# A change to a kernel

A Trainium2 kernel in raw Bass. Each change is traced through the code before it is run; then its result is given, and at the end why.

## The inputs

From the reference program:

~~~python
kernel_name = 'mk_xattn_ffn_d2_seqx_r8_d1ad93'
~~~

The reference program's inputs, by name, type and shape:

~~~text
x: float32 [4, 256, 256]
ctx_1024: float32 [4, 256, 128]
mask_BxS2_bf1: bool [4, 256]
L0_xattn_in_proj_w: float32 [256, 128]
L0_xattn_conv_w: float32 [256, 4]
L0_xattn_conv_b: float32 [256]
L0_xattn_x_proj_w: float32 [40, 256]
L0_xattn_dt_proj_w: float32 [256, 8]
L0_xattn_dt_proj_b: float32 [256]
L0_xattn_A_log: float32 [256, 16]
L0_xattn_D: float32 [256]
L0_ffn_gate_w: float32 [32, 256]
L0_ffn_w_gate_proj: float32 [32, 96, 256]
L0_ffn_w_up_proj: float32 [32, 96, 256]
L0_ffn_w_down_proj: float32 [32, 256, 96]
L1_xattn_Wq: float32 [256, 2048]
L1_xattn_Wk: float32 [128, 1024]
L1_xattn_Wv: float32 [128, 1024]
L1_xattn_Wo: float32 [2048, 256]
L1_ffn_centroids: float32 [16, 256]
L1_ffn_gate_bias: float32 [16]
L1_ffn_wg_s: float32 [256, 256]
L1_ffn_wu_s: float32 [256, 256]
L1_ffn_wd_s: float32 [256, 256]
L1_ffn_wg: float32 [16, 256, 128]
L1_ffn_wu: float32 [16, 256, 128]
L1_ffn_wd: float32 [16, 128, 256]
~~~

## The kernel

This version passes the check below. Parts that the changes do not touch are left out, as marked.

~~~python
from contextlib import ExitStack
import concourse.bass as bass
from concourse import mybir
F32 = mybir.dt.float32
F32R = mybir.dt.float32r
U8 = mybir.dt.uint8
ALU = mybir.AluOpType
ACT = mybir.ActivationFunctionType
AX_X = mybir.AxisListType.X
P = 128
BATCHES, SEQ, WIDTH = 4, 256, 256
TOKENS = BATCHES * SEQ
CHUNKS = TOKENS // P
HALVES = 2
HT = TOKENS // HALVES
HC = CHUNKS // HALVES
HB = BATCHES // HALVES
WH = WIDTH // P
# ... lines 19 to 22 left out
E1, I1, TOP1 = 16, 128, 2
# ... lines 24 to 28 left out
HEADS, KV_HEADS, HD = 16, 8, 128
GROUP = HEADS // KV_HEADS
# ... lines 31 to 47 left out
BLOCKS = HT * TOP1 // P + E1 - 1
PAIRS = (BLOCKS + 1) // 2
ROUNDS = HALVES * PAIRS
# ... lines 51 to 59 left out
        self.engine, self.sem, self.passed = engine, sem, {}
    def wait_ge(self, name, count):
        if count > self.passed.get(name, 0):
            self.engine.wait_ge(self.sem(name), count)
            self.passed[name] = count
# ... lines 65 to 76 left out
def build(nc, x, ctx_t, key_mask, in_proj_t, ssm_small, x_proj_t, dt_proj_t, gate_t, centroids_t, gate_bias,
          ffn0_w, attn_proj_w, attn_out_w, ffn1_w, out):
    stack = ExitStack()
    with stack:
        sem = Signals(nc, stack)
        top, region_of = [(nc.sbuf_base + 63) // 64 * 64], {}
        def place(name, shape, dtype=F32):
            size = 1
            for n in shape[1:]:
                size *= n
            size *= 1 if dtype == U8 else 4
            t = nc.alloc_sbuf_tensor_at(name, shape, dtype, offset=top[0])
            region_of[name] = top[0]
            top[0] += (size + 31) // 32 * 32
            return t
# ... lines 92 to 94 left out
        x_tok = place("x_tok", [P, CHUNKS, WIDTH])
# ... lines 96 to 114 left out
        x_norm = place("x_norm", [P, HC, WIDTH])
# ... lines 116 to 119 left out
        logits = place("logits", [P, HC, E0])
# ... lines 121 to 124 left out
        route_t = place("route_t", [E0, HT])
# ... lines 126 to 131 left out
        top[0] = region_of["hidden0_hi"]
        fold_raw = [place(f"fold_raw{i}", [P, PIECE + WO_PIECE]) for i in range(2)]
        assert top[0] <= region_of["route_bc0"]
        top[0] = region_of["route_bc0"]
        fold_t = [place(f"fold_t{i}", [P, PIECE]) for i in range(2)]
        assert top[0] <= end
        top[0] = region_of["w2_hi"]
        fold_sb = [place(f"fold_sb{i}", [P, 2 * WO_PIECE]) for i in range(2)]
        assert top[0] <= region_of["gated0"]
        top[0] = region_of["gated0"]
# ... lines 142 to 144 left out
        top[0] = region_of["hidden2_lo"]
# ... lines 146 to 155 left out
        top[0] = end
# ... lines 157 to 169 left out
        for i, parts in enumerate((("u_sb", "delta"), ("delta_u", "z_gate"))):
            pair = []
# ... lines 172 to 176 left out
        top[0] = shared_region
        ctx_hi = place("ctx_hi", [P, TOKENS], F32R)
        ctx_lo = place("ctx_lo", [P, TOKENS], F32R)
        mask_bias = place("mask_bias", [P, BATCHES, SEQ])
# ... lines 181 to 188 left out
        attention_end = top[0]
        top[0] = region_of["gated0"]
        q_split = [split_pair(f"q_t{i}", [P, HT]) for i in range(4)]
        assert top[0] <= shared_region
        top[0] = (nc.sbuf_usable_end - 4 * E1 * PIECE) // 32 * 32
        assert top[0] >= attention_end
        experts = place("experts", [P, E1 * 3, WIDTH])
        experts_end = top[0]
        top[0] = region_of["xt_whole"]
# ... lines 198 to 203 left out
        weight_of = [place(f"weight_of{h}", [P, TOP1, HC]) for h in range(HALVES)]
        ends = place("ends", [P, TOP1 + 1, HC])
        slot_of_token = [place(f"slot_of_token{h}", [P, TOP1, HC], I32) for h in range(HALVES)]
        blocks_of = place("blocks_of", [P, E1])
        base_of = place("base_of", [P, E1])
        numbers = place("numbers", [P, BLOCKS])
        compared = place("compared", [P, 8, E1])
# ... lines 211 to 225 stand in the diff
        bank = [banks[:, i, :] for i in range(8)]
        decay_bank = [banks[:, 2 + EH * i:2 + EH * (i + 1), :] for i in range(2)]
        bc_dram = nc.dram_tensor("bc_scratch", (2 * DS, TOKENS), F32).ap()
        fold_dram = nc.dram_tensor("fold_scratch", (KV_HEADS, P, 2 * WO_PIECE), F32).ap()
        route_dram = [nc.dram_tensor(f"route_scratch{h}", (E0, HT), F32).ap() for h in range(HALVES)]
        slots_dram = [nc.dram_tensor(f"slots_scratch{h}", (BLOCKS * P, WIDTH), F32).ap() for h in range(HALVES)]
# ... lines 232 to 241 left out
        GROUPS, HEAD_UNITS = len(groups), len(heads)
        units0 = [(c, h) for h in range(HALVES) for c in range(FFN0_CHUNKS)]
        units1 = [(c, h) for h in range(HALVES) for c in range(SHARED_CHUNKS)]
        U0, U1 = len(units0), len(units1)
        units = [(0, c, h) for c, h in units0] + [(1, c, h) for c, h in units1]
        routed = [layer == 0 for layer, c, _ in units]
# ... lines 248 to 292 left out
        def half_and_pair(r):
            return divmod(r, PAIRS)
        def blocks_in(r):
            return min(2, BLOCKS - 2 * (r % PAIRS))
        def rows_of(dram, r):
# ... lines 298 to 304 stand in the diff
            return min(u for u, (n, _, h) in enumerate(units) if (n, h) == (layer, half))
        def ffn0_segments(c):
# ... lines 307 to 321 left out
        def half_of(k):
            return k % 2
# ... lines 324 to 351 left out
        def _(e):
            at = Waits(e, sem)
            held, misc_taken = {}, [0]
            def take(b, freed):
                if b in held:
                    at.wait_ge(*held[b])
                held[b] = freed
                return bank[b]
            def misc(key, freed, ring=(0, 1)):
                b = bank_of[key] = ring[misc_taken[0] % 2]
                misc_taken[0] += 1
                return take(b, freed)
# ... lines 364 to 420 left out
                last.then_inc(sem("acc_turn"), 1)
            def turn_x(k, w, ring=(0, 1)):
                at.wait_ge("x_norm", k - 1)
                ps = misc(("xt", k, w), ("xt_lo", 2 * (k - 2) + w + 1), ring)
                for j in range(HC):
                    last = e.transpose(ps[:, j * P:(j + 1) * P], x_norm[:, j, w * P:(w + 1) * P], identity[:, :])
                last.then_inc(sem("x_turn"), 1)
            def route_logits_whole():
                at.wait_ge("xt_whole", WH)
                at.wait_ge("ld_late", 64)
                ps = misc(("logits", 0), ("route_t", 1), (2, 3))
# ... lines 432 to 443 stand in the diff
                last.then_inc(sem("logits"), 1)
            def turn_logits(k, ring=(0, 1)):
                r = router_of(k)
                n = E0 if r < 2 else E1
                at.wait_ge("route_t", r + 1)
                freed = ("logits_kept", r + 1) if r < 2 else ("affinity", r - 1)
                ps = misc(("logits_t", r), freed, ring)
                for j in range(HC):
                    last = e.transpose(ps[:, j * n:(j + 1) * n], route_t[0:n, j * P:(j + 1) * P], identity[0:n, 0:n])
                last.then_inc(sem("logits_turn"), 1)
            def turn_route(k, ring=(0, 1)):
                r = router_of(k)
                n = E0 if r < 2 else E1
                at.wait_ge("route_w", r + 1)
                ps = misc(("route", r), ("route_rows", r + 1), ring)
                for j in range(HC):
                    last = e.transpose(ps[0:n, j * P:(j + 1) * P], route_w[:, j, 0:n], identity[:, :])
                last.then_inc(sem("route_turn"), 1)
            def gate_up_whole(u):
                w = w_whole[u % WHOLE_SLOTS]
                at.wait_ge(f"ld_whole{u % WHOLE_SLOTS}", 16 * (u // WHOLE_SLOTS + 1))
                at.wait_ge("xt_whole", WH)
# ... lines 466 to 472 left out
            def down_whole(u):
# ... lines 474 to 481 left out
                last.then_inc(sem("down"), 1)
            def gate_up(u):
# ... lines 484 to 498 left out
            def down(u):
# ... lines 500 to 508 left out
                for w in range(WH):
                    b = acc_banks(k)[w]
                    ps = take(b, (f"acc_copy{w}", k - 3)) if first else bank[b]
                    cut = slice(2 * WIDTH + w * P, 2 * WIDTH + (w + 1) * P)
                    last = product3(e, ps[:, :], hi[:, cut], lo[:, cut], s_hi[:, :], s_lo[:, :], first, final)
                last.then_inc(sem("down"), 1)
            def spread_route(u):
                at.wait_ge("route_rows", 1)
                at.wait_ge("consts", 7)
# ... lines 518 to 528 stand in the diff
                    e.matmul(ps[:, j * E1:HC * E1], every[:, :], flat[:, 0:(HC - j) * E1], start=False, stop=False)
                for j in range(HC):
                    last = e.matmul(ps[:, HC * E1:(HC + 1) * E1], every[:, :], sel[:, j, :], start=False,
                                    stop=j == HC - 1)
                last.then_inc(sem("places"), 1)
            def transition(k, step, ring=(0, 1)):
# ... lines 535 to 550 stand in the diff
                at.wait_ge(f"ld_fold{g % 2}", 32 * (g // 2 + 1))
                for k, (b, n) in enumerate(zip(fold_banks(2 * g), (4, 2))):
                    ps = take(b, ("fold_t", 2 * g + k + 1))
# ... lines 554 to 629 left out
            def project(g, q):
                if g >= GROUPS:
                    return
                half, kv = groups[g]
                at.wait_ge("w_lo", nth_split(proj_piece[g]))
                hi, lo = w_split[split_slot[proj_piece[g]]]
                at.wait_ge("xt_lo", xt_turned(4 + half))
                ps = misc(("q", g, q), ("q_lo", GROUP * g + q + 1))
                for w in range(WH):
                    cut = slice((q * WH + w) * CTX, (q * WH + w + 1) * CTX)
                    last = product3(e, ps[:, :], hi[:, cut], lo[:, cut], xt_hi[half][:, w, :],
                                    xt_lo[half][:, w, :], w == 0, w == WH - 1)
                last.then_inc(sem("q"), 1)
            def scores(i):
# ... lines 644 to 654 left out
                last.then_inc(sem("scores"), 1)
            def turn_probs(i):
                at.wait_ge("normed", i + 1)
                ps = take(6, ("probs_t_lo", i + 1))
                for s in range(2):
                    for r in range(2):
                        last = e.transpose(ps[:, s * SEQ + r * P:s * SEQ + (r + 1) * P],
                                           probs[i % 3][:, r, s * P:(s + 1) * P], identity[:, :])
                last.then_inc(sem("probs_turn"), 1)
            def head_output(i):
                half, kv, q, b = heads[i]
                g, j = i // (GROUP * HB), i // HB
                at.wait_ge("ctx_tok_lo", HALVES)
                at.wait_ge("probs_t_lo", i + 1)
                p_hi, p_lo = probs_t[i % 2]
                ps = take(7, ("head_lo", j + 1)) if b == 0 else bank[7]
                for s in range(2):
                    t = (half * HB + b) * (SEQ // P) + s
                    last = product3(e, ps[:, b * SEQ:(b + 1) * SEQ], ctx_tok_hi[:, t, :], ctx_tok_lo[:, t, :],
                                    p_hi[:, s, :], p_lo[:, s, :], s == 0, s == 1)
                last.then_inc(sem("head"), 1)
            def project_out(i):
# ... lines 677 to 684 left out
                first, final = (kv, q) == (0, 0), (kv, q) == (KV_HEADS - 1, GROUP - 1)
                for w in range(WH):
                    ps = take(2 + w, (f"acc_copy{w}", 6 + half - 3)) if first else bank[2 + w]
# ... lines 688 to 712 stand in the diff
                    return
                h, pair = half_and_pair(r)
                at.wait_ge("expert_of", h + 1)
                for j in range(blocks_in(r)):
                    expert[r, j] = e.value_load(expert_of[h][0:1, 2 * pair + j:2 * pair + j + 1],
                                                min_val=0, max_val=E1 - 1)
            def turn_slots(r):
                if r >= ROUNDS:
# ... lines 721 to 727 stand in the diff
                                           slots_in[r % 3][:, j, w * P:(w + 1) * P], identity[:, :])
                last.then_inc(sem("slots_turn"), 1)
            def gate_up_slots(r):
                at.wait_ge("ld_experts", 16 * E1)
                at.wait_ge("slots_t", r + 1)
                ps = take(4 + r % 2, ("slots_hid", r + 1))
                for j in range(blocks_in(r)):
                    for w in range(WH):
                        last = e.matmul(ps[:, j * WIDTH:(j + 1) * WIDTH].rearrange("p (k i) -> p k i", k=2),
                                        slots_t[r % 2][:, w, j * P:(j + 1) * P],
                                        experts[:, bass.ds(expert[r, j] * 3, 2), w * P:(w + 1) * P],
                                        start=w == 0, stop=w == WH - 1)
                last.then_inc(sem("slots_gate_up"), 1)
            def turn_hid(r):
                if not 0 <= r < ROUNDS:
                    return
                at.wait_ge("slots_hid", r + 1)
# ... lines 745 to 747 left out
                last.then_inc(sem("hid_turn"), 1)
            def down_slots(r):
                if not 0 <= r < ROUNDS:
                    return
                at.wait_ge("hid_t", r + 1)
                ps = take(2 + r % 2, ("slots_out", r + 1))
                for j in range(blocks_in(r)):
                    last = e.matmul(ps[:, j * WIDTH:(j + 1) * WIDTH], hid_t[r % 2][:, j * P:(j + 1) * P],
# ... lines 756 to 788 stand in the diff
            transition(9, 2, (4, 5))
        @block.scalar
        def _(e):
            at = Waits(e, sem)
            def copy(out, source, name):
                e.activation(out, source, ACT.Copy).then_inc(sem(name), 1)
# ... lines 795 to 898 left out
                last.then_inc(sem("x_norm"), 1)
# ... lines 900 to 913 left out
            def activate_gate(u):
                at.wait_ge("gate", u + 1)
                if u >= 2:
                    at.wait_ge("mul", muls[u - 2])
                    at.wait_ge("hid", u - 1)
                e.activation(gated[u % 2][:, :], bank[4 + 2 * (u % 2)][:, :], ACT.Silu).then_inc(sem("silu"), 1)
            def round_hidden(u):
                if whole(u):
                    return
                at.wait_ge("hid", u + 1)
                at.wait_ge("down", u - 2)
                copy(hidden_split[u % 3][0][:, :], bank[5 + 2 * (u % 2)][:, :], "hid_hi")
# ... lines 926 to 1016 left out
            def round_projected(g, q):
                if g < GROUPS:
                    j = GROUP * g + q
                    at.wait_ge("q", j + 1)
                    at.wait_ge("scores", HB * (j - 3))
# ... lines 1022 to 1026 left out
            def round_head(i):
                if heads[i][3] == HB - 1:
# ... lines 1029 to 1031 left out
                    copy(head_out[j % 2][0][:, :], bank[7][:, :], "head_hi")
            def soften(i):
                at.wait_ge("masked", 2 * i + 2)
                at.wait_ge("probs_turn", i - 2)
                for r in range(2):
# ... lines 1037 to 1042 stand in the diff
            for i in range(HEAD_UNITS + 4):
                if 0 <= i - 2 < HEAD_UNITS:
                    round_probs(i - 2)
                if i < HEAD_UNITS:
# ... lines 1047 to 1049 left out
                if i < HEAD_UNITS and i % HB == 0:
                    round_projected(i // (GROUP * HB) + 1, i // HB % GROUP)
                if i in split_in_attention:
                    round_weights(split_in_attention[i])
                if 3 <= i <= 8:
# ... lines 1055 to 1095 stand in the diff
            at = Waits(e, sem)
            own = Chain(at, "vector_chain")
# ... lines 1098 to 1117 left out
            def find_variance(h):
                own.settle()
                for j in range(HC):
                    own.step(e.bn_aggr(mean_var[h][:, j, :], stats[h][:, j, :]))
                own.settle()
                e.tensor_scalar(rstd[h][:, :], mean_var[h][:, :, 1], LN_EPS, None, ALU.add).then_inc(sem("var"), 1)
            def normalise_x(k):
# ... lines 1125 to 1128 left out
                if k == 7:
                    at.wait_ge("scattered0", 16 * TOP1 * HC)
# ... lines 1131 to 1133 left out
                last.then_inc(sem("x_norm"), 1)
            def find_x_shift(k):
                h = half_of(k)
                at.wait_ge("rstd", k + 1)
                at.wait_ge("x_norm", k - 2)
                e.scalar_tensor_tensor(out=x_shift[:, :], in0=mean_var[h][:, :, 0], scalar=-1.0, in1=rstd[h][:, :],
                                       op0=ALU.mult, op1=ALU.mult).then_inc(sem("shift"), 1)
            def find_z_shift(h):
                at.wait_ge("rstd", h + 1)
                e.scalar_tensor_tensor(out=z_shift[:, h * HC:(h + 1) * HC], in0=mean_var[h][:, :, 0], scalar=-1.0,
                                       in1=rstd[h][:, :], op0=ALU.mult, op1=ALU.mult).then_inc(sem("shift"), 1)
# ... lines 1145 to 1270 left out
            def count_blocks(k):
# ... lines 1272 to 1285 left out
                e.scalar_tensor_tensor(out=place_of[:, :, :], in0=base_of[:, :].unsqueeze(1).broadcast_to([P, HC, E1]),
                                       scalar=float(P), in1=ps[:, 0:HC * E1].rearrange("p (j n) -> p j n", j=HC),
                                       op0=ALU.mult, op1=ALU.add).then_inc(sem("base"), 1)
                at.wait_ge("base", r - 1)
# ... lines 1290 to 1292 left out
            def find_slots(k):
# ... lines 1294 to 1299 left out
                e.tensor_scalar(slot_of_token[h][:, :, :], ends[:, 0:TOP1, :], -1.0, None,
                                ALU.add).then_inc(sem("slot_of"), 1)
            def find_expert_of(k):
# ... lines 1303 to 1312 left out
                e.tensor_scalar(expert_of[h][:, :], begun[:, :], -1.0, None, ALU.add).then_inc(sem("expert_of"), 1)
            def find_weights(k):
                h = half_of(k)
                own.settle()
                at.wait_ge("route_w", router_of(k) + 1)
                for m in range(TOP1):
                    own.step(e.tensor_tensor(chosen[:, :, :], place_of[:, :, :],
                                             ends[:, m, :].unsqueeze(2).broadcast_to([P, HC, E1]), ALU.is_equal))
                    own.settle()
                    own.step(e.tensor_tensor(chosen[:, :, :], chosen[:, :, :], route_w[:, :, 0:E1], ALU.mult))
                    own.settle()
                    own.step(e.tensor_reduce(weight_of[h][:, m, :], chosen[:, :, :], AX_X, ALU.add))
                    own.settle()
            def move_route(k):
# ... lines 1327 to 1329 left out
                e.tensor_copy(route_t[0:n, :], bank[bank_of["route", r]][0:n, :]).then_inc(sem("route_rows"), 1)
            def copy_acc(k):
                at.wait_ge(*finished(k))
                at.wait_ge("acc_turn", 2 * (k - 4))
                e.tensor_copy(acc_sb[:, 1, :], bank[acc_banks(k)[1]][:, :]).then_inc(sem("acc_copy1"), 1)
            def add_acc(k, pair):
                at.wait_ge("acc_turn", 2 * (k - 4) + pair + 1)
                add_to_x(half_of(k) * HC + 2 * pair, bank_of["acc", k, pair], "added", 2 * (k - 4) + pair + 1)
                if k < 8:
                    for l in range(2):
                        chunk_stats(half_of(k), 2 * pair + l)
            def transition(k, step):
# ... lines 1342 to 1358 left out
                if step == 12:
                    count_blocks(k)
# ... lines 1361 to 1367 stand in the diff
                g, h = gated[u % 2][:, :], bank[5 + 2 * (u % 2)][:, :]
                if whole(u):
                    e.tensor_tensor(h, g, h, ALU.mult).then_inc(sem("mul"), 1)
# ... lines 1371 to 1375 left out
                    at.wait_ge("down", u - 2)
                    e.tensor_tensor(hidden_whole[u % 3][:, :], h, route_bc[route_slot[u]][:, :],
                                    ALU.mult).then_inc(sem("hid"), 1)
                elif routed[u]:
                    e.tensor_tensor(h, g, h, ALU.mult).then_inc(sem("mul"), 1)
                    at.wait_ge("mul", muls[u])
                    at.wait_ge(f"ld_route{route_slot[u]}", route_landed[u])
                    e.tensor_tensor(h, h, route_bc[route_slot[u]][:, :], ALU.mult).then_inc(sem("hid"), 1)
                else:
                    e.scalar_tensor_tensor(out=h, in0=g, scalar=SHARED_RATIO, in1=h, op0=ALU.mult,
                                           op1=ALU.mult).then_inc(sem("hid"), 1)
            def rest_hidden(u):
                if whole(u):
                    return
                hi, lo = hidden_split[u % 3]
                at.wait_ge("hid_hi", nth_pair(u))
                split_rest(lo[:, :], bank[5 + 2 * (u % 2)][:, :], hi[:, :], "hid_lo")
# ... lines 1393 to 1401 left out
            e.tensor_scalar(decay[:, :, :], decay[:, :, :], -1.0, None, ALU.mult).then_inc(sem("decay_neg"), 1)
            at.wait_ge("conv", 2 * HALVES)
# ... lines 1404 to 1438 left out
            for u in range(U0):
# ... lines 1440 to 1446 left out
                if u == U0 - 8:
                    at.wait_ge("ld_late", 64)
                    e.tensor_scalar(mask_bias[:, :, :], mask_u8[:, :, :], 1.0, -MASKED, ALU.subtract,
                                    ALU.mult).then_inc(sem("mask_bias"), 1)
                    e.tensor_reduce(any_valid[:, :], mask_u8[:, :, :], AX_X, ALU.max).then_inc(sem("mask_bias"), 1)
# ... lines 1452 to 1482 left out
            def mask_scores(i):
                half, kv, q, b = heads[i]
                at.wait_ge("scores", i + 1)
                at.wait_ge("mask_bias", 1)
# ... lines 1487 to 1495 left out
            def rest_head(i):
                if heads[i][3] == HB - 1:
                    j = i // HB
# ... lines 1499 to 1504 stand in the diff
            for i in range(HEAD_UNITS + 4):
                if i < HEAD_UNITS:
                    mask_scores(i)
                if 0 <= i - 2 < HEAD_UNITS:
# ... lines 1509 to 1511 left out
                if 0 <= i - 3 < HEAD_UNITS:
                    rest_head(i - 3)
                if i < HEAD_UNITS and i % HB == 0:
                    rest_projected(i // (GROUP * HB) + 1, i // HB % GROUP)
                if 3 <= i <= 8:
# ... lines 1517 to 1592 stand in the diff
            own = Chain(at, "gpsimd_chain")
            def scale_norm(h, count):
# ... lines 1595 to 1626 left out
            def scan_drive(h, n):
# ... lines 1628 to 1633 left out
                e.tensor_tensor(drive[i % 2][:, :, :], delta_u[:, h, :, :],
                                b_rows[i % 3][:, :].unsqueeze(1).broadcast_to([P, EH, HT]),
                                ALU.mult).then_inc(sem("drive"), 1)
# ... lines 1637 to 1646 left out
            def make_sort_consts():
# ... lines 1648 to 1652 left out
                e.affine_select(out=earlier[:, :], in_=earlier[:, :], compare_op=ALU.is_ge, fill=0.0, base=-1,
# ... lines 1654 to 1668 stand in the diff
                at.wait_ge("routed", h * HC * TOP1)
                for m in range(TOP1):
                    for j in range(HC):
                        e.indirect_dma_start(
                            back[m * HC + j][:, :], None, outs_dram[h],
                            bass.IndirectOffsetOnAxis(slot_of_token[h][:, m, j:j + 1], 0)
                        ).then_inc(sem(f"back{m}"), 16)
            for u in range(U0):
# ... lines 1677 to 1683 left out
                if u == U0 - 8:
                    at.wait_ge("ctx_hi", 1)
# ... lines 1686 to 1689 left out
            def normalise(i):
                half, kv, q, b = heads[i]
                t = half * HB + b
                at.wait_ge("mask_bias", 2)
# ... lines 1694 to 1697 left out
                e.tensor_tensor(probs[i % 3][:, :, :], probs[i % 3][:, :, :],
                                row_scale[i % 3][:, :].unsqueeze(2).broadcast_to([P, 2, SEQ]),
                                ALU.mult).then_inc(sem("normed"), 1)
            for i in range(HEAD_UNITS + 4):
                if i < HEAD_UNITS:
# ... lines 1703 to 1705 left out
                if i == 5:
# ... lines 1707 to 1716 stand in the diff
        def _(e):
            at = Waits(e, sem)
            def load(dst, src, name):
                e.dma_start(dst, src).then_inc(sem(name), 16)
            def fetch(p):
                if p >= PIECES:
                    return
                if p < WHOLE:
                    at.wait_ge("down", p - WHOLE_SLOTS + 1)
# ... lines 1726 to 1752 left out
            def store_route(k):
                r = router_of(k)
                at.wait_ge("route_rows", r + 1)
                e.dma_start(route_dram[half_of(k)], route_t[0:E0, :]).then_inc(sem("route_stored"), 16)
# ... lines 1757 to 1780 left out
            def store_out(k, pair):
                t = half_of(k) * HC + 2 * pair
                at.wait_ge("added", 2 * (k - 4) + pair + 1)
                at.wait_ge("routed", (k - 8) * TOP1 * HC + HC + 2 * pair + 2)
                e.dma_start(out_dram[:, t:t + 2, :], x_tok[:, t:t + 2, :]).then_inc(sem("out_stored"), 16)
# ... lines 1786 to 1845 left out
            def clear_slots(h):
                at.wait_ge("sort_consts", 1)
                e.dma_start(slots_dram[h].rearrange("(b p) w -> p b w", p=P),
                            nothing[:, :].unsqueeze(1).broadcast_to([P, BLOCKS, WIDTH])).then_inc(sem("cleared"), 16)
            def load_expert(x):
                at.wait_ge("y_added", 2 * HALVES)
                load(experts[:, 3 * x:3 * x + 3, :].rearrange("p k n -> p (k n)"), ffn1_w[SHARED_CHUNKS + x], "ld_experts")
# ... lines 1853 to 1859 stand in the diff
            def store_slots(r):
                if not 0 <= r < ROUNDS:
                    return
                at.wait_ge("slots_out", r + 1)
                e.dma_start(rows_of(outs_dram, r),
                            slots_out[r % 3][:, 0:blocks_in(r), :]).then_inc(sem(f"outs_stored{r % 3}"), 16)
# ... lines 1866 to 1873 left out
                    load_expert(EXPERT_LOADS[i])
# ... lines 1875 to 1886 stand in the diff
            at.wait_ge("route_stored", 16 * HALVES)
# ... lines 1888 to 1937 left out
~~~

## The check

Each version is built for the chip and then run in the instruction-level simulator with its race detector on. The run must end, and the outputs must be finite and agree with the reference within bounds. A version can fail by a data race, a semaphore race, a deadlock, NaN or inf, wrong values, a read of memory that it has not written, or a refusal by the build. The simulator fills memory that was never written with NaN and refuses most reads of bytes that still belong to an earlier tile. The race detector takes semaphore waits and drains, with what follows from them, as order. Queue order serves between TensorE's matmuls and transposes, except in the row-tile case below; on another engine it does not order a compute instruction's write after an earlier compute instruction's read, whatever the distance. It also counts as data races, when nothing orders them, two engines on one PSUM bank and 32-partition quadrant, reads included; two matmuls from different row tiles of one tiling mode into one bank and quadrant; and two Pool instructions in which different Q7 cores both read or both write the same 16 partitions, the cores being counted from each operand's start partition. A wait on an engine's compute instruction covers its earlier compute instructions. Most reads of SBUF or PSUM bytes last written under another tensor's name are refused, padding included.

## Change 1, to the kernel above

~~~diff
--- before.py
+++ after.py
@@ -211,15 +211,19 @@
         begun = place("begun", [P, BLOCKS])
         expert_of = [place(f"expert_of{h}", [P, BLOCKS], I32) for h in range(HALVES)]
         assert top[0] <= region_of["acc_sb"]
-        top[0] = region_of["mask_bias"]
+        top[0] = attention_end
         slots_in = [place(f"slots_in{i}", [P, 2, WIDTH]) for i in range(3)]
-        slots_t = [place(f"slots_t{i}", [P, WH, 2 * P]) for i in range(2)]
+        assert top[0] <= region_of["experts"]
+        top[0] = region_of["ctx_hi"]
         slots_gate = [place(f"slots_gate{i}", [P, 2, I1]) for i in range(2)]
         slots_hid = [place(f"slots_hid{i}", [P, 2, I1]) for i in range(2)]
         hid_t = [place(f"hid_t{i}", [P, 2 * P]) for i in range(2)]
+        assert top[0] <= region_of["mask_bias"]
+        top[0] = region_of["mask_bias"]
+        slots_t = [place(f"slots_t{i}", [P, WH, 2 * P]) for i in range(2)]
         slots_out = [place(f"slots_out{i}", [P, 2, WIDTH]) for i in range(3)]
         back = [place(f"back{i}", [P, WIDTH]) for i in range(TOP1 * HC)]
-        assert top[0] <= region_of["experts"]
+        assert top[0] <= attention_end
         top[0] = max(attention_end, experts_end)
         assert max(scan_end, top[0]) <= nc.sbuf_usable_end, (scan_end, top[0], nc.sbuf_usable_end)
         banks = stack.enter_context(nc.psum_tensor("bank", [P, 8, 512], F32))
@@ -298,7 +302,6 @@
             h, pair = half_and_pair(r)
             n = blocks_in(r)
             return dram[h][2 * pair * P:(2 * pair + n) * P, :].rearrange("(j p) w -> p j w", p=P)
-        GATHER_AFTER = {PAIRS + 3: 0, ROUNDS + 2: 1}
         def last_of(layer, half):
             return max(u for u, (n, _, h) in enumerate(units) if (n, h) == (layer, half))
         def first_of(layer, half):
@@ -432,12 +435,12 @@
                 for w in range(WH):
                     last = e.matmul(ps[0:E0, :], gate_raw[:, w, :], xt_whole[:, w, :], start=w == 0, stop=w == WH - 1)
                 last.then_inc(sem("logits"), 1)
-            def route_logits(k):
+            def route_logits(k, ring=(0, 1)):
                 r, half = router_of(k), half_of(k)
                 n, w_hi, w_lo = (E0, gate_hi, gate_lo) if r < 2 else (E1, cent_hi, cent_lo)
                 at.wait_ge("xt_lo", xt_turned(k))
                 at.wait_ge("gates_split", 4)
-                ps = misc(("logits", r), ("route_t", r + 1))
+                ps = misc(("logits", r), ("route_t", r + 1), ring)
                 for w in range(WH):
                     last = product3(e, ps[0:n, :], w_hi[:, w, :], w_lo[:, w, :], xt_hi[half][:, w, :],
                                     xt_lo[half][:, w, :], w == 0, w == WH - 1)
@@ -518,11 +521,11 @@
                 ps = take(2 + u, ("early_route", u + 1))
                 e.matmul(ps[:, :], route_pick[:, u * P:(u + 1) * P], route_t[:, :],
                          start=True, stop=True).then_inc(sem("spread"), 1)
-            def count_earlier(k):
+            def count_earlier(k, ring=(0, 1)):
                 r = router_of(k)
                 at.wait_ge("sel", r - 1)
                 at.wait_ge("sort_consts", 5)
-                ps = misc(("places", r), ("base", r - 1))
+                ps = misc(("places", r), ("base", r - 1), ring)
                 flat = sel[:, :, :].rearrange("p j n -> p (j n)")
                 e.matmul(ps[:, 0:HC * E1], earlier[:, :], flat, start=True, stop=False)
                 for j in range(1, HC):
@@ -535,16 +538,16 @@
                 if step in (1, 2):
                     turn_acc(k, step - 1, ring)
                 if step in (5, 6):
-                    turn_x(k, step - 5)
+                    turn_x(k, step - 5, ring)
                 if step == 7:
-                    route_logits(k)
+                    route_logits(k, ring)
                 if step == 8:
-                    turn_logits(k)
+                    turn_logits(k, ring)
                 if step == 11:
                     if router_of(k) < 2:
-                        turn_route(k)
+                        turn_route(k, ring)
                     else:
-                        count_earlier(k)
+                        count_earlier(k, ring)
             def fold_turn(g):
                 raw = fold_raw[g % 2]
                 at.wait_ge("consts", 3)
@@ -688,25 +691,6 @@
                     cut = slice(q * WIDTH + w * P, q * WIDTH + (w + 1) * P)
                     last = product3(e, ps[:, :], hi[:, cut], lo[:, cut], h_hi[:, :], h_lo[:, :], first, final)
                 last.then_inc(sem("out"), 1)
-            for q in range(GROUP):
-                project(0, q)
-            for i in range(HEAD_UNITS + 4):
-                if i < HEAD_UNITS:
-                    scores(i)
-                if 0 <= i - 2 < HEAD_UNITS:
-                    turn_probs(i - 2)
-                if 0 <= i - 3 < HEAD_UNITS:
-                    head_output(i - 3)
-                if 0 <= i - 4 < HEAD_UNITS:
-                    project_out(i - 4)
-                if i < HEAD_UNITS and i % HB == 0:
-                    project(i // (GROUP * HB) + 1, i // HB % GROUP)
-                if 3 <= i <= 8:
-                    transition(5, i - 2, (2, 3))
-                if HEAD_UNITS // 2 + 3 <= i < HEAD_UNITS // 2 + 15:
-                    transition(6, i - HEAD_UNITS // 2 - 3)
-                if i == HEAD_UNITS:
-                    gate_up(U0)
             expert = {}
             def find_experts(r):
                 if r >= ROUNDS:
@@ -721,7 +705,7 @@
                     return
                 n = blocks_in(r)
                 at.wait_ge(f"ld_slots{r % 3}", 16 * (r // 3 + 1))
-                ps = take(6, ("slots_t", r + 1))
+                ps = take(0, ("slots_t", r + 1))
                 for j in range(n):
                     for w in range(WH):
                         last = e.transpose(ps[:, (w * 2 + j) * P:(w * 2 + j + 1) * P],
@@ -756,33 +740,56 @@
                                     experts[:, bass.ds(expert[r, j] * 3 + 2, 1), :].rearrange("p a n -> p (a n)"),
                                     start=True, stop=True)
                 last.then_inc(sem("slots_down"), 1)
-            gate_up(U0 + 1)
-            transition(7, 1)
-            down(U0)
-            transition(7, 2)
-            find_experts(0)
-            turn_slots(0)
-            down(U0 + 1)
-            for r in range(ROUNDS + 2):
+            for q in range(GROUP):
+                project(0, q)
+            for i in range(HEAD_UNITS + 4):
+                if i < HEAD_UNITS:
+                    scores(i)
+                if 0 <= i - 2 < HEAD_UNITS:
+                    turn_probs(i - 2)
+                if 0 <= i - 3 < HEAD_UNITS:
+                    head_output(i - 3)
+                if 0 <= i - 4 < HEAD_UNITS:
+                    project_out(i - 4)
+                if i < HEAD_UNITS and i % HB == 0:
+                    project(i // (GROUP * HB) + 1, i // HB % GROUP)
+                if 3 <= i <= 8:
+                    transition(5, i - 2, (2, 3) if i <= 4 else (0, 1))
+                if HEAD_UNITS // 2 + 3 <= i < HEAD_UNITS // 2 + 15:
+                    transition(6, i - HEAD_UNITS // 2 - 3)
+                if i == HEAD_UNITS:
+                    find_experts(0)
+                    turn_slots(0)
+                if i == HEAD_UNITS + 1:
+                    find_experts(1)
+                    gate_up_slots(0)
+                    turn_slots(1)
+            routing = (1, 6)
+            for r in range(1, ROUNDS + 2):
                 find_experts(r + 1)
                 turn_slots(r + 1)
                 if r < ROUNDS:
                     gate_up_slots(r)
                 turn_hid(r - 1)
-                if r == ROUNDS:
-                    gate_up(U0 + 2)
-                if r == ROUNDS + 1:
-                    gate_up(U0 + 3)
+                if r >= ROUNDS:
+                    gate_up(U0 + r - ROUNDS)
                 down_slots(r - 2)
                 if r == 1:
-                    transition(7, 5)
-                    transition(7, 6)
-                if r in (2, 3):
-                    transition(7, r + 5)
-                if r == 5:
-                    transition(7, 11)
-                if r in (6, 7):
-                    transition(8, r - 5)
+                    transition(7, 1, routing)
+                    transition(7, 2, routing)
+                if r == 2:
+                    transition(7, 5, routing)
+                    transition(7, 6, routing)
+                if r in (3, 4):
+                    transition(7, r + 4, routing)
+                if r == 6:
+                    transition(7, 11, routing)
+            down(U0)
+            gate_up(U0 + 2)
+            down(U0 + 1)
+            gate_up(U0 + 3)
+            transition(8, 1, (2, 3))
+            transition(8, 2, (2, 3))
             down(U0 + 2)
             down(U0 + 3)
             transition(9, 1, (4, 5))
@@ -1037,6 +1044,22 @@
                     last = e.activation(probs[i % 3][:, r, :], scores_sb[i % 2][:, r, :], ACT.Exp, scale=-1.0,
                                         bias=row_min[i % 2][:, r:r + 1], accum_out=row_sum[i % 3][:, r:r + 1])
                 last.then_inc(sem("exp"), 1)
+            def copy_slots(r):
+                if r >= ROUNDS:
+                    return
+                at.wait_ge("slots_turn", r + 1)
+                at.wait_ge("slots_gate_up", r - 1)
+                n = blocks_in(r) * P
+                copy(slots_t[r % 2][:, :, 0:n], bank[0][:, :].rearrange("p (w s) -> p w s", w=WH)[:, :, 0:n], "slots_t")
+            def activate_slots(r):
+                if r >= ROUNDS:
+                    return
+                at.wait_ge("slots_gate_up", r + 1)
+                at.wait_ge("slots_hid", r - 1)
+                n = blocks_in(r)
+                e.activation(slots_gate[r % 2][:, 0:n, :],
+                             bank[4 + r % 2][:, :].rearrange("p (j k i) -> p j k i", j=2, k=2)[:, 0:n, 0, :],
+                             ACT.Silu).then_inc(sem("slots_silu"), 1)
             copy_acc(5)
             for q in range(GROUP):
                 round_projected(0, q)
@@ -1055,41 +1078,28 @@
                     transition(5, i - 2)
                 if HEAD_UNITS // 2 + 3 <= i < HEAD_UNITS // 2 + 15:
                     transition(6, i - HEAD_UNITS // 2 - 3)
-            def copy_slots(r):
-                if r >= ROUNDS:
-                    return
-                at.wait_ge("slots_turn", r + 1)
-                at.wait_ge("slots_gate_up", r - 1)
-                n = blocks_in(r) * P
-                copy(slots_t[r % 2][:, :, 0:n], bank[6][:, :].rearrange("p (w s) -> p w s", w=WH)[:, :, 0:n], "slots_t")
-            def activate_slots(r):
-                if r >= ROUNDS:
-                    return
-                at.wait_ge("slots_gate_up", r + 1)
-                at.wait_ge("slots_hid", r - 1)
-                n = blocks_in(r)
-                e.activation(slots_gate[r % 2][:, 0:n, :],
-                             bank[4 + r % 2][:, :].rearrange("p (j k i) -> p j k i", j=2, k=2)[:, 0:n, 0, :],
-                             ACT.Silu).then_inc(sem("slots_silu"), 1)
+                if i == HEAD_UNITS:
+                    copy_slots(0)
+                if i == HEAD_UNITS + 1:
+                    activate_slots(0)
+                    copy_slots(1)
             copy_acc(7)
-            activate_gate(U0)
-            round_hidden(U0)
-            activate_gate(U0 + 1)
-            round_hidden(U0 + 1)
-            copy_slots(0)
-            for r in range(ROUNDS + 2):
+            for r in range(1, ROUNDS + 2):
                 copy_slots(r + 1)
                 activate_slots(r)
-                if r == 0:
-                    transition(8, 0)
-                if r == 1:
+                if r == 2:
                     transition(7, 5)
                     transition(7, 6)
-                if r in (2, 3):
-                    transition(7, r + 5)
+                if r in (3, 4):
+                    transition(7, r + 4)
                 if r >= ROUNDS:
-                    activate_gate(U0 + 2 + r - ROUNDS)
-                    round_hidden(U0 + 2 + r - ROUNDS)
+                    activate_gate(U0 + r - ROUNDS)
+                    round_hidden(U0 + r - ROUNDS)
+            activate_gate(U0 + 2)
+            transition(8, 0)
+            round_hidden(U0 + 2)
+            activate_gate(U0 + 3)
+            round_hidden(U0 + 3)
             transition(9, 0)
         @block.vector
         def _(e):
@@ -1361,7 +1371,6 @@
                     find_slots(k)
                 if step == 13:
                     find_expert_of(k)
-                    find_weights(k)
             def multiply_hidden(u):
                 at.wait_ge("silu", u + 1)
                 at.wait_ge("up", u + 1)
@@ -1499,6 +1508,40 @@
                     hi, lo = head_out[j % 2]
                     at.wait_ge("head_hi", j + 1)
                     split_rest(lo[:, :], bank[7][:, :], hi[:, :], "head_lo")
+            def multiply_slots(r):
+                if r >= ROUNDS:
+                    return
+                n = blocks_in(r)
+                at.wait_ge("slots_silu", r + 1)
+                at.wait_ge("hid_turn", r - 1)
+                e.tensor_tensor(slots_hid[r % 2][:, 0:n, :], slots_gate[r % 2][:, 0:n, :],
+                                bank[4 + r % 2][:, :].rearrange("p (j k i) -> p j k i", j=2, k=2)[:, 0:n, 1, :],
+                                ALU.mult).then_inc(sem("slots_hid"), 1)
+            def copy_hid(r):
+                if not 0 <= r < ROUNDS:
+                    return
+                n = blocks_in(r) * P
+                at.wait_ge("hid_turn", r + 1)
+                at.wait_ge("slots_down", r - 1)
+                e.tensor_copy(hid_t[r % 2][:, 0:n], bank[7][:, 0:n]).then_inc(sem("hid_t"), 1)
+            def keep_slots(r):
+                if not 0 <= r < ROUNDS:
+                    return
+                n = blocks_in(r)
+                at.wait_ge("slots_down", r + 1)
+                at.wait_ge(f"outs_stored{r % 3}", 16 * (r // 3))
+                e.tensor_copy(slots_out[r % 3][:, 0:n, :].rearrange("p j w -> p (j w)"),
+                              bank[2 + r % 2][:, 0:n * WIDTH]).then_inc(sem("slots_out"), 1)
+            def add_routed(h):
+                for m in range(TOP1):
+                    at.wait_ge(f"back{m}", 16 * HC * (h + 1))
+                    for j in range(HC):
+                        i = m * HC + j
+                        if m > 0:
+                            at.wait_ge("routed", h * HC * TOP1 + j + 1)
+                        e.scalar_tensor_tensor(out=x_tok[:, h * HC + j, :], in0=back[i][:, :],
+                                               scalar=weight_of[h][:, m, j:j + 1], in1=x_tok[:, h * HC + j, :],
+                                               op0=ALU.mult, op1=ALU.add).then_inc(sem("routed"), 1)
             copy_acc(5)
             for q in range(GROUP):
                 rest_projected(0, q)
@@ -1517,76 +1560,49 @@
                     transition(5, i - 2)
                 if HEAD_UNITS // 2 + 3 <= i < HEAD_UNITS // 2 + 17:
                     transition(6, i - HEAD_UNITS // 2 - 3)
-            def multiply_slots(r):
-                if r >= ROUNDS:
-                    return
-                n = blocks_in(r)
-                at.wait_ge("slots_silu", r + 1)
-                at.wait_ge("hid_turn", r - 1)
-                e.tensor_tensor(slots_hid[r % 2][:, 0:n, :], slots_gate[r % 2][:, 0:n, :],
-                                bank[4 + r % 2][:, :].rearrange("p (j k i) -> p j k i", j=2, k=2)[:, 0:n, 1, :],
-                                ALU.mult).then_inc(sem("slots_hid"), 1)
-            def copy_hid(r):
-                if not 0 <= r < ROUNDS:
-                    return
-                n = blocks_in(r) * P
-                at.wait_ge("hid_turn", r + 1)
-                at.wait_ge("slots_down", r - 1)
-                e.tensor_copy(hid_t[r % 2][:, 0:n], bank[7][:, 0:n]).then_inc(sem("hid_t"), 1)
-            def keep_slots(r):
-                if not 0 <= r < ROUNDS:
-                    return
-                n = blocks_in(r)
-                at.wait_ge("slots_down", r + 1)
-                at.wait_ge(f"outs_stored{r % 3}", 16 * (r // 3))
-                e.tensor_copy(slots_out[r % 3][:, 0:n, :].rearrange("p j w -> p (j w)"),
-                              bank[2 + r % 2][:, 0:n * WIDTH]).then_inc(sem("slots_out"), 1)
-            def add_routed(h):
-                for m in range(TOP1):
-                    at.wait_ge(f"back{m}", 16 * HC * (h + 1))
-                    for j in range(HC):
-                        i = m * HC + j
-                        if m > 0:
-                            at.wait_ge("routed", h * HC * TOP1 + j + 1)
-                        e.scalar_tensor_tensor(out=x_tok[:, h * HC + j, :], in0=back[i][:, :],
-                                               scalar=weight_of[h][:, m, j:j + 1], in1=x_tok[:, h * HC + j, :],
-                                               op0=ALU.mult, op1=ALU.add).then_inc(sem("routed"), 1)
+                if i == HEAD_UNITS // 2 + 18:
+                    find_weights(6)
+                if i == HEAD_UNITS + 2:
+                    multiply_slots(0)
             copy_acc(7)
-            multiply_hidden(U0)
-            add_acc(7, 0)
-            rest_hidden(U0)
-            multiply_hidden(U0 + 1)
-            add_acc(7, 1)
-            rest_hidden(U0 + 1)
-            find_variance(half_of(7))
-            for r in range(ROUNDS + 2):
+            for r in range(1, ROUNDS + 2):
                 multiply_slots(r)
                 copy_hid(r - 1)
-                if r == 0:
-                    transition(8, 0)
+                if r == 1:
+                    transition(7, 1)
+                    transition(7, 2)
+                    transition(7, 3)
+                if r == 2:
                     transition(7, 4)
                 keep_slots(r - 2)
-                if r == 1:
+                if r == 2:
                     transition(7, 5)
                     transition(7, 6)
-                if r == 4:
+                if r == 5:
                     transition(7, 9)
                     transition(7, 10)
-                if r == 5:
+                if r == 6:
                     transition(7, 12)
-                if r in (6, 7):
-                    transition(8, r - 5)
                 if r == 8:
                     transition(7, 13)
+                if r == 10:
+                    find_weights(7)
                 if r == PAIRS + 7:
                     add_routed(0)
                 if r >= ROUNDS:
-                    multiply_hidden(U0 + 2 + r - ROUNDS)
-                    rest_hidden(U0 + 2 + r - ROUNDS)
+                    multiply_hidden(U0 + r - ROUNDS)
+                    rest_hidden(U0 + r - ROUNDS)
+            multiply_hidden(U0 + 2)
+            transition(8, 0)
+            rest_hidden(U0 + 2)
+            multiply_hidden(U0 + 3)
+            rest_hidden(U0 + 3)
+            transition(8, 1)
+            transition(8, 2)
             transition(9, 0)
+            add_routed(1)
             transition(9, 1)
             transition(9, 2)
-            add_routed(1)
         @block.gpsimd
         def _(e):
             at = Waits(e, sem)
@@ -1654,15 +1670,13 @@
                                 pattern=[[1, P]], channel_multiplier=-1).then_inc(sem("sort_consts"), 1)
                 e.iota(numbers[:, :], pattern=[[1, BLOCKS]], base=1, channel_multiplier=0,
                        allow_small_or_imprecise_dtypes=True).then_inc(sem("sort_consts"), 1)
-            def scatter_x(h):
+            def scatter_x(h, i):
+                m, j = divmod(i, HC)
                 at.wait_ge("x_norm", 5 + h)
                 at.wait_ge("slot_of", h + 1)
                 at.wait_ge("cleared", 16 * HALVES)
-                for m in range(TOP1):
-                    for j in range(HC):
-                        e.indirect_dma_start(
-                            slots_dram[h], bass.IndirectOffsetOnAxis(slot_of_token[h][:, m, j:j + 1], 0),
-                            x_norm[:, j, :], None).then_inc(sem(f"scattered{h}"), 16)
+                e.indirect_dma_start(slots_dram[h], bass.IndirectOffsetOnAxis(slot_of_token[h][:, m, j:j + 1], 0),
+                                     x_norm[:, j, :], None).then_inc(sem(f"scattered{h}"), 16)
             def gather_outs(h):
                 for i in range(3):
                     at.wait_ge(f"outs_stored{i}", 16 * (((h + 1) * PAIRS - i + 2) // 3))
@@ -1707,10 +1721,11 @@
                     scale_norm(1, 6)
                 if i == HEAD_UNITS // 2 + 6:
                     scale_norm(0, 7)
-                if i == HEAD_UNITS // 2 + 17:
-                    scatter_x(0)
+                if 0 <= i - HEAD_UNITS // 2 - 17 < TOP1 * HC:
+                    scatter_x(0, i - HEAD_UNITS // 2 - 17)
             scale_norm(1, 8)
-            scatter_x(1)
+            for i in range(TOP1 * HC):
+                scatter_x(1, i)
             gather_outs(0)
             gather_outs(1)
         @block.sync
@@ -1853,7 +1868,6 @@
             def load_slots(r):
                 if r >= ROUNDS:
                     return
-                at.wait_ge("out", HEADS * HALVES)
                 at.wait_ge(f"scattered{r // PAIRS}", 16 * TOP1 * HC)
                 at.wait_ge("slots_turn", r - 2)
                 load(slots_in[r % 3][:, 0:blocks_in(r), :], rows_of(slots_dram, r), f"ld_slots{r % 3}")
@@ -1875,12 +1889,11 @@
             for r in range(3):
                 load_slots(r)
             for r in range(ROUNDS + 2):
+                load_slots(r + 3)
                 store_slots(r - 2)
-                load_slots(r + 3)
-                if r in (PAIRS + 9, PAIRS + 10):
-                    store_out(8, r - PAIRS - 9)
-            for pair in range(HC // 2):
-                store_out(9, pair)
+            for k in (8, 9):
+                for pair in range(HC // 2):
+                    store_out(k, pair)
             at.wait_ge("bc_stored", 16 * HALVES)
             for i in range(2):
                 at.wait_ge(f"fold_stored{i}", 16 * KV_HEADS // 2)
~~~

### Trace

1. The hunks in order.
- Placement: `slots_in` moves to `attention_end`. `slots_gate`, `slots_hid` and `hid_t` move to `ctx_hi`. `slots_t`, `slots_out` and `back` start at `mask_bias`.
- `GATHER_AFTER` goes.
- TensorE helpers: `ring` reaches `turn_x`, `route_logits`, `turn_logits`, `turn_route` and `count_earlier`. `turn_slots` takes bank 0 instead of 6.
- TensorE order: rounds 0 and 1 start inside the attention tail. Transition 7 runs in rounds 1 to 6 on ring (1, 6). The shared FFN units and transition 8 come after the rounds.
- ScalarE: matching moves, with `copy_slots` reading bank 0.
- VectorE: `find_weights` leaves step 13, transition 7 and the shared units shift, transition 8 comes late, and `add_routed(1)` moves ahead of `transition(9, 1)`.
- GpSimd: scatters are issued one per trip.
- Sync: the `out` wait leaves `load_slots`, load precedes store, and output stores come last.

2. Sizes: HC=4, TOP1=2, HEAD_UNITS = 2·8·2·2 = 64, BLOCKS = 8+15 = 23, PAIRS=12, ROUNDS=24. At `ctx_hi`: 2048+2048+2048 = 6144 bytes, against 8192 for `ctx_hi` and `ctx_lo`. From `mask_bias`: 4096+6144+8192 = 18432 bytes, and `slots_in` needs 6144. Lines 181 to 188 are left out, so those two limits cannot be formed.

3. Can the first slot writes overtake attention reads? `copy_slots(0)` writes `slots_t[0]` over `mask_bias` at ScalarE i=64. `soften(63)` has waited `masked` ≥ 128, after VectorE's masking of head 63, if it sits in the i<64 part as its argument suggests. `slots_gate[0]` is written after `slots_gate_up` ≥ 1, and that TensorE instruction follows `scores(63)`, whatever that reads. `slots_out[0]` waits for `slots_down` ≥ 1, after `head_output(63)` and `project_out(63)`. The early load of `slots_in` touches only bytes beyond `attention_end`.

4. Banks. `turn_slots(0)` takes bank 0 through `held`, so it waits for the last misc user; `turn_slots(1)` waits `slots_t` ≥ 1, supplied at ScalarE i=64. From r=1 the routing ring is (1, 6), rounds use 0, 2 to 5 and 7, so rounds and routing share none. Bank 6 is held by `probs_t_lo`, which `take` awaits. At r=24 `gate_up(U0)` takes banks 4 and 5, held by `slots_hid`; at r=25 the next unit's bank 7 is held by `hid_t` 24, which VectorE gives at r=24.

5. Round waits. Sync at r=0 loads slot 3 after `slots_turn` ≥ 1. At r=9 it loads 12 and waits `scattered1`, which needs `slot_of` ≥ 2 from VectorE r=6. That needs `count_earlier(7)` at TensorE r=6, whose `turn_slots(7)` needs load 7, issued at sync r=4. By r=8 sync has stored rounds up to 6, and VectorE r=6 needs only `outs_stored1` ≥ 16 for `keep_slots(4)`. No cycle. `find_experts(12)` at TensorE r=11 needs step 13 of VectorE r=8; also met. The last trips, r=24 and 25, load nothing.

6. Does `transition(8, 0)` between `activate_gate(U0 + 2)` and `round_hidden(U0 + 2)` block? `units1` has `h` outermost. With two shared chunks, as four units imply, U0 and U0+1 finish half 0. The copy waits for `down(U0 + 1)`, which TensorE issues before `gate_up(U0 + 3)` and which needs no later ScalarE work. No cycle.

7. `find_weights(6)` at i=50 reads `place_of` and `ends` before transition 7 rewrites them at r=6. `find_weights(7)` at r=10 follows steps 12 and 13. Both end in `own.settle()`, ahead of the `weight_of` readers. `normalise_x(7)` still waits `scattered0` ≥ 128 before rewriting `x_norm`.

8. `x_tok`, half 0: `add_routed(0)` now runs at r=19, before `add_acc(8, ·)`. What orders the later read and write? `add_acc` waits `acc_turn` ≥ 9. That TensorE transpose needs the copies of accumulator 8, and VectorE's own `acc_copy1` comes after `add_routed(0)` in its stream. A wait on an engine's compute instruction covers its earlier compute instructions, so this pair is ordered by the round trip VectorE → TensorE → VectorE.

9. `x_tok`, half 1: the new order is `transition(9, 0)`, `add_routed(1)`, `transition(9, 1)`. Here `acc_copy1` is incremented before `add_routed(1)`, so the same round trip does not cover it. In `add_routed(1)`, m=0 gives `routed` 9 to 12 for chunks 4 to 7. For m=1 the waits are `routed` ≥ 9, 10, 11, 12. The m=1 instructions on chunks 4 and 5 raise it to 13 and 14, and nothing on VectorE waits for those.

10. Next, `add_acc(9, 0)` runs `at.wait_ge("acc_turn", 11)` and then `add_to_x(4, ...)`, updating chunks 4 and 5. `acc_turn` 11 comes from `turn_acc(9, 0)`, after `down(U0 + 3)` and the copies of accumulator 9. None depends on m=1 of `add_routed(1)`. Each m=1 instruction has `in1=x_tok[...]` and `out=x_tok[...]`; the add then writes the same bytes. VectorE queue order does not order a write after an earlier read in this check. The Trainium skill (VectorE: DVE Perf Modes) also says the drain does not make a same-engine read after write safe.

11. Could `add_to_x` hide a wait? Its body is left out. It receives the name and the count its own increment reaches, and `chunk_stats` follows at once, which suits a wait after the add. That explains the old order, where `add_routed(1)` followed the add. It gives nothing for `routed`, and the printed call passes no such count. For pair 1, chunks 6 and 7 have the same gap unless the wait on `added` 11 covers them: it does, since that instruction stands later in the VectorE stream. Pair 0 remains. The store waits `routed` ≥ 14 and `added`, which orders sync only.

12. Weighing: no printed deadlock or bank clash was found, and two space limits rest on unseen lines. The remaining fault is the unordered pair on `x_tok[:, 4:6, :]` between m=1 of `add_routed(1)` and `add_acc(9, 0)`. The forecast is a data race reported near the end of the kernel, the main doubt being a hidden wait in `add_to_x`.

Verdict before the run: it fails with a data race (chance of passing: 24 in 100).

### Result

The version failed with a data race.

~~~text
RaceCondition: Single-core race (core 0)
READ(x_tok_50) without proper synchronization with prior op WRITE(x_tok_50) which is DVE instruction #1013, but this READ is only synchronized with DVE instructions through #1012.
Prior Instruction I-8744 : DVE TensorScalarPtr wait:S[routed]>=9 out=[dt.float32@x_tok_50_set+1024:[[2048, 128], [1, 256]]] in=[dt.float32@back4_230_set:[[256, 128], [1, 256]], dt.float32@weight_of1_201_set+4:[[8, 128], [1, 1]], dt.float32@x_tok_50_set+1024:[[2048, 128], [1, 256]]] op0=AluOpType.mult reverse0=False op1=AluOpType.add reverse1=False apply_transpose=False is_tensor_scalar_addr=False is_scalar_tensor_tensor=True is_tensor_tensor_scan=False negate_second_output=False  update:S[routed]++1
Current Instruction I-8752 : DVE TensorTensor wait:S[acc_turn]>=11 out=[dt.float32@x_tok_50_set+1024:[[2048, 128], [1, 512]]] in=[dt.float32@x_tok_50_set+1024:[[2048, 128], [1, 512]], dt.float32@bank_set+2048:[[4096, 128], [1, 512]]] op=AluOpType.add  update:S[added]++1
~~~

## Trying a fix

Steps 9 and 10 found this: I-8744 is m=1, j=0 of `add_routed(1)`, with `routed` ≥ 9; I-8752 is `add_acc(9, 0)`, with `acc_turn` ≥ 11. Pair 1 may need cover too, since the body of `add_to_x` is left out and for k=9 `add_acc` calls no `chunk_stats`. A wait for all 16 `routed` increments serves both pairs.

~~~diff
--- before.py
+++ after.py
@@ -1602,4 +1602,5 @@
             transition(9, 0)
             add_routed(1)
+            at.wait_ge("routed", HALVES * TOP1 * HC)
             transition(9, 1)
             transition(9, 2)
~~~

The wait reaches 2·2·4 = 16, the count after the last m=1 addition, before either `add_acc(9, ·)` touches chunks 4 to 7. Every increment is issued earlier on VectorE, so no deadlock arises. Half 0 keeps the order from its `acc_copy1` round trip. The stores wait for both counts. The remaining risk is a later fault in the left-out tail or wrong values that the race hid. Chance of passing: 90 in 100.

The patched version passed the check.

The run confirms that the wait gives the order which the check demands; the patched version was not run on a chip. It cures the fault and keeps the new order. Pair 0 needs only 14 of the 16 increments, so its add also waits for two additions that it does not need. That pair 1 needed cover is a guess at the left-out `add_to_x`: no run tested it alone.

## Why change 1 failed

The deciding rule is the check's: only waits, drains and what follows from them count as order on VectorE. Before the change `add_routed(1)` came after both adds of transition 9, so no add had to follow it. The order from those adds to the routed reads likely rested on a wait inside the left-out `add_to_x`.

The Trainium skill (VectorE: DVE Perf Modes) measures stale reads between consecutive DVE ops, but says one intervening op removes them. Here three ops follow the chunk 4 write and two follow the chunk 5 write, so that measurement, made on other ops, suggests no stale read here. It is no guarantee, and neither version was run on a chip.

The trace in hindsight. The forecast was right. Steps 9 and 10 decided it, naming the exact pair and the wait on 11.

Step 1's "The shared FFN units and transition 8 come after the rounds" is not exact: on TensorE `gate_up(U0)` and `gate_up(U0 + 1)` stand in trips 24 and 25, ahead of `down_slots(22)` and `down_slots(23)`, as step 4 takes them.

Step 5's "needs only `outs_stored1` ≥ 16" holds only for what that trip needs from sync's stores. Taken as all its waits it is false: the same trip also waits `slots_down` ≥ 5, `slots_silu` ≥ 7 and `hid_turn` ≥ 6.

Step 11 claims more than the print shows in "it does": no VectorE wait on `added` 11 is printed for k=9, and `chunk_stats` runs only `if k < 8`. The order before the change, which passed with `add_routed(1)` right after the adds, suggests such a wait inside `add_to_x`, but the first run stopped at pair 0. So pair 1 was not shown to be covered. The patched version covers it in either case, with `routed` ≥ 16.

The first result settles that `add_to_x` hides no sufficient wait before its add. Both space limits in step 2 held, since the build finished. Steps 8 and 11 leaned on left-out bodies, and step 6 inferred two shared chunks; the pass of the patched version shows no fault there.

To carry over. When a read-modify-write block on VectorE moves ahead of another update of the same tile, find a wait or drain that covers the block's last access to it: a wait on that instruction or on a later compute instruction of its engine, directly or through other engines. A round trip begun by an instruction before the moved block does not cover it.
